# A change to a kernel

A Trainium2 kernel in raw Bass. Each change is traced through the code before it is run; then its result is given, and at the end why.

## The inputs

From the reference program:

~~~python
kernel_name = 'mk_macaron_d1_jaxref_r4_7a5e9a'
_drawn_inputs = setup_inputs
def setup_inputs(seed: int=0):
    np.random.seed(seed)
    _w = jnp.asarray
    def _L0_attn_setup():
        import jax, jax.numpy as jnp
        import numpy as np
        DIM = 256
        NUM_HEADS = 16
        DIM_HEAD = DIM // NUM_HEADS
        def _softmax(logits, axis=-1):
            logits = logits - jnp.max(logits, axis=axis, keepdims=True)
            e = jnp.exp(logits)
            return e / jnp.sum(e, axis=axis, keepdims=True)
        key = jax.random.key(seed)
        kx, kq, kk, kv, ko = jax.random.split(key, 5)
        s = 1.0 / np.sqrt(DIM)
        return {'x': jax.random.normal(kx, (4, 512, DIM), dtype=jnp.float32), 'Wq': jax.random.uniform(kq, (DIM, DIM), jnp.float32, -s, s), 'Wk': jax.random.uniform(kk, (DIM, DIM), jnp.float32, -s, s), 'Wv': jax.random.uniform(kv, (DIM, DIM), jnp.float32, -s, s), 'Wo': jax.random.uniform(ko, (DIM, DIM), jnp.float32, -s, s)}
    _L0_attn_in = _L0_attn_setup()
    def _L0_ffn_setup():
        import jax, jax.numpy as jnp
        import numpy as np
        BLOCK = 16
        _GRID = jnp.array([0.0, 0.5, 1.0, 1.5, 2.0, 3.0, 4.0, 6.0], dtype=jnp.float32)
        _MID = jnp.array([0.25, 0.75, 1.25, 1.75, 2.5, 3.5, 5.0], dtype=jnp.float32)
        def fp4_quant_dequant(x):
            shape = x.shape
            xb = x.reshape(shape[:-1] + (shape[-1] // BLOCK, BLOCK))
            scale = jnp.max(jnp.abs(xb), axis=-1, keepdims=True) / 6.0
            scale = jnp.maximum(scale, jnp.float32(1e-12))
            xn = xb / scale
            idx = jnp.searchsorted(_MID, jnp.abs(xn))
            q = _GRID[idx] * jnp.sign(xn) * scale
            return q.reshape(shape)
        def fp4_linear(x, w):
            xq = fp4_quant_dequant(x)
            wq = fp4_quant_dequant(w)
            return jnp.einsum('bsk,nk->bsn', xq, wq)
        key = jax.random.key(seed)
        k1, k2, k3, k4 = jax.random.split(key, 4)
        H, I = (256, 704)
        x = jax.random.normal(k1, (4, 1024, H), dtype=jnp.float32)
        w_gate = jax.random.normal(k2, (I, H), dtype=jnp.float32) * 0.02
        w_up = jax.random.normal(k3, (I, H), dtype=jnp.float32) * 0.02
        w_down = jax.random.normal(k4, (H, I), dtype=jnp.float32) * 0.02
        return {'x': x, 'w_gate': w_gate, 'w_up': w_up, 'w_down': w_down}
    _L0_ffn_in = _L0_ffn_setup()
    _d = {'L0_attn_x': _L0_attn_in['x'], 'L0_attn_Wq': _L0_attn_in['Wq'], 'L0_attn_Wk': _L0_attn_in['Wk'], 'L0_attn_Wv': _L0_attn_in['Wv'], 'L0_attn_Wo': _L0_attn_in['Wo'], 'L0_ffn_w_gate': _L0_ffn_in['w_gate'], 'L0_ffn_w_up': _L0_ffn_in['w_up'], 'L0_ffn_w_down': _L0_ffn_in['w_down']}
    _x0 = _d['L0_attn_x']
    _d['L0_attn_x'] = jax.random.normal(jax.random.fold_in(jax.random.key(seed), 1), (8, 1024, 256), dtype=_x0.dtype)
    del _x0
    return _d
def setup_inputs(seed=0):
    import zlib
    import numpy as np
    out = dict(_drawn_inputs(seed))
    spreads = {}
    factors = {'L0_attn_Wq': 5.036, 'L0_attn_Wk': 4.892}
    for name, (base, spread) in spreads.items():
        noise = np.random.default_rng([zlib.crc32(name.encode()), seed]).standard_normal(out[name].shape)
        drawn = base * np.exp(spread * noise) if base else spread * noise
        out[name] = jnp.asarray(drawn.astype(out[name].dtype))
    for name, factor in factors.items():
        out[name] = (out[name] * factor).astype(out[name].dtype)
    return out
~~~

## The kernel

This version passes the check below. Parts that the changes do not touch are left out, as marked.

~~~python
import numpy as np
import concourse.bass as bass
from concourse import mybir
from contextlib import ExitStack
F32 = mybir.dt.float32
BF16 = mybir.dt.bfloat16
F32R = mybir.dt.float32r
U32 = mybir.dt.uint32
ALU = mybir.AluOpType
ACT = mybir.ActivationFunctionType
AX = mybir.AxisListType
P = 128
BATCH, SEQ, DIM = 8, 1024, 256
HIDDEN = 704
# ... lines 15 to 18 left out
KD = DIM // P
KH = -(-HIDDEN // P)
LAST_H = HIDDEN - (KH - 1) * P
BLK = 16
NB_D, NB_H = DIM // BLK, HIDDEN // BLK
# ... lines 24 to 28 left out
MAGIC_SCALE = float(2 ** 22)
MAGIC_FLOOR = 1.5 * MAGIC_SCALE
# ... lines 31 to 42 left out
def blocks(ap):
    return ap.rearrange("p (b i) -> p b i", i=BLK)
def spread(ap, n=BLK):
    return ap.unsqueeze(2).broadcast_to([ap.shape[0], ap.shape[1], n])
def passes(a, b):
    return (a[0], b[0]), (a[0], b[1]), (a[1], b[0])
def build(nc, x_in, wq_in, wk_in, wv_in, wo_in, wg_in, wu_in, wd_in, y_out):
    V, S, G, T = nc.vector, nc.scalar, nc.gpsimd, nc.tensor
    top = ExitStack()
    with top:
        def sem(name):
            return top.enter_context(nc.semaphore(name))
        def sb(ctx, name, shape, dt):
            return ctx.enter_context(nc.sbuf_tensor(name, shape, dt))
        gu_ps = top.enter_context(nc.psum_tensor("gu_ps", [P, 3, CHUNK], F32))
        xd_ps = top.enter_context(nc.psum_tensor("xd_ps", [P, CHUNK], F32))
        hT_ps = top.enter_context(nc.psum_tensor("hT_ps", [P, 2, CHUNK], F32))
        av_ps = top.enter_context(nc.psum_tensor("av_ps", [P, 2, CHUNK], F32))
        bank = [gu_ps[:, 0, :], gu_ps[:, 1, :], gu_ps[:, 2, :], xd_ps[:, :]]
        wide = [hT_ps[:, :, :], av_ps[:, :, :]]
        xs = sb(top, "xs", [P, TILES, DIM], F32)
        def split_weight(ctx, name, shape):
            return [sb(ctx, f"{name}_{part}", shape, F32R) for part in ("hi", "lo")]
# ... lines 66 to 72 stand in the diff
        ident_bf = sb(top, "ident_bf", [P, P], BF16)
        mask_qk = sb(top, "mask_qk", [P, CHUNK], F32)
        mask_kq = sb(top, "mask_kq", [P, P], BF16)
        minus_half = sb(top, "minus_half", [P, 4], F32)
        eps_tile = sb(top, "eps_tile", [P, 4], F32)
        def group_buffers(ctx, r):
            return (sb(ctx, f"q_stack{r}", [P, GROUP, SEQ], BF16), sb(ctx, f"k_stack{r}", [P, GROUP, SEQ], BF16),
                    sb(ctx, f"v_group{r}", [P, SEQ_TILES, GROUP, VCOLS], F32))
        ring = [group_buffers(top, 0)]
        until_qkv = top.enter_context(ExitStack())
        wqkvT = split_weight(until_qkv, "wqkvT", [P, 3, KD, DIM])
        qk_parts = [nc.dram_tensor(f"{n}_parts", [3, DIM, ROWS], BF16, kind="Internal").ap() for n in "qk"]
        v_ones = nc.dram_tensor("v_ones", [TILES, P, HEADS, VCOLS], F32, kind="Internal").ap()
        max_rows = nc.dram_tensor("max_rows", [BATCH * GROUPS, 2, GROUP * SEQ], BF16, kind="Internal").ap()
        attn_rows = nc.dram_tensor("attn_rows", [ROWS, DIM], F32, kind="Internal").ap()
# ... lines 88 to 90 left out
        with ExitStack() as ctx:
            raw = [sb(ctx, "raw_gate", [P, KH, DIM], F32), sb(ctx, "raw_up", [P, KH, DIM], F32),
                   sb(ctx, "raw_down", [P, KD, KH * P], F32)]
            raw_qkvo = sb(ctx, "raw_qkvo", [P, 4, KD, DIM], F32)
            WN = KH * DIM
            amax, neg_scale, dscale, rec = (sb(ctx, f"w_{n}", [P, 3, WN // BLK], F32)
                                            for n in ("amax", "neg_scale", "dscale", "rec"))
            vv = sb(ctx, "w_v", [P, 3, WN], F32)
            mm = sb(ctx, "w_magic", [P, WN], F32)
            uu = sb(ctx, "w_u", [P, WN], F32)
            zeroed, consts, negated, w_step, w_rec, w_over, w_fp4, w_ready, w_tp, w_hi, w_rest, w_lo = (
# ... lines 102 to 128 left out
            fours = [turns[i:i + 4] for i in range(0, len(turns), 4)]
            def place(q, slot, cols, rows):
                return bank[q % W_BANKS][0:cols, slot * P:slot * P + rows]
            with nc.Block() as block:
                @block.sync
                def _(sp):
                    sp.wait_ge(zeroed, 1)
                    for w, src in enumerate((wg_in, wu_in)):
# ... lines 137 to 139 left out
                        sp.dma_start(raw[w][0:LAST_H, KH - 1, :], src[full:HIDDEN, :]).then_inc(w_loaded[w], 16)
                    down = wd_in.rearrange("(o p) n -> p o n", p=P)
                    sp.dma_start(raw[2][:, :, 0:HIDDEN], down).then_inc(w_loaded[2], 16)
                    sp.dma_start(raw[2][:, :, HIDDEN:KH * P], down[:, :, (KH - 1) * P:HIDDEN]).then_inc(w_loaded[2], 16)
# ... lines 144 to 150 left out
                def _(pool):
                    G.memset(ident[:], 0.0).then_inc(consts, 1)
                    G.memset(mask_qk[:], 0.0).then_inc(consts, 1)
                    G.memset(mask_kq[:], 0.0).then_inc(consts, 1)
                    G.memset(minus_half[:], -0.5).then_inc(consts, 1)
                    G.memset(eps_tile[:], EPS).then_inc(consts, 1)
                    pool.wait_ge(consts, 5)
                    G.affine_select(out=ident[:], in_=ident[:], compare_op=ALU.not_equal, fill=1.0, base=0,
                                    pattern=[[-1, P]], channel_multiplier=1).then_inc(consts, 1)
                    G.affine_select(out=mask_qk[:], in_=mask_qk[:], compare_op=ALU.is_ge, fill=MASKED, base=CHUNK - P,
                                    pattern=[[-1, CHUNK]], channel_multiplier=1).then_inc(consts, 1)
                    G.affine_select(out=mask_kq[:], in_=mask_kq[:], compare_op=ALU.is_ge, fill=MASKED, base=0,
                                    pattern=[[1, P]], channel_multiplier=-1).then_inc(consts, 1)
                    pool.wait_ge(consts, 6)
                    G.tensor_copy(ident_bf[:], ident[:]).then_inc(consts, 1)
                    def over_scale(w):
                        n = sizes[w]
                        pool.wait_ge(w_rec, w + 1)
                        G.tensor_tensor(blocks(vv[:, w, :n]), blocks(flat_raw[w]), spread(rec[:, w, :n // BLK]),
                                        ALU.mult).then_inc(w_over, 1)
                    def times_scale(w):
                        n = sizes[w]
                        pool.wait_ge(w_fp4, w + 1)
                        G.tensor_tensor(blocks(flat_raw[w]), blocks(vv[:, w, :n]), spread(neg_scale[:, w, :n // BLK]),
                                        ALU.mult).then_inc(w_ready, 1)
                    over_scale(0)
                    over_scale(1)
                    times_scale(0)
                    over_scale(2)
                    times_scale(1)
# ... lines 181 to 186 stand in the diff
                    V.tensor_scalar(neg_ident[:], ident[:], -1.0, None, ALU.mult).then_inc(negated, 1)
                    steps = 0
                    def scale(w):
                        nonlocal steps
                        nb = sizes[w] // BLK
                        dve.wait_ge(w_loaded[w], 32)
                        V.tensor_reduce(amax[:, w, :nb], blocks(flat_raw[w]), AX.X, ALU.max,
                                        apply_absolute_value=True).then_inc(w_step, 1)
                        dve.wait_ge(w_step, steps + 1)
                        V.tensor_scalar(dscale[:, w, :nb], amax[:, w, :nb], TIE_DOWN / 6.0, SCALE_MIN * TIE_DOWN,
                                        ALU.mult, ALU.max).then_inc(w_step, 1)
                        V.tensor_scalar(neg_scale[:, w, :nb], amax[:, w, :nb], -1.0 / 6.0, -SCALE_MIN, ALU.mult,
                                        ALU.min).then_inc(w_step, 1)
                        dve.wait_ge(w_step, steps + 3)
                        V.reciprocal(rec[:, w, :nb], dscale[:, w, :nb]).then_inc(w_rec, 1)
                        steps += 3
                    def fp4(w):
# ... lines 204 to 206 left out
                        V.tensor_scalar(m.bitcast(U32), v.bitcast(U32), EXPONENT_BITS, HALF_MANTISSA,
                                        ALU.bitwise_and, ALU.bitwise_or).then_inc(w_step, 1)
                        dve.wait_ge(w_step, steps + 1)
                        V.tensor_scalar(m, m, 1.5, MAGIC_SCALE, ALU.max, ALU.mult).then_inc(w_step, 1)
                        dve.wait_ge(w_step, steps + 2)
                        V.tensor_tensor(u, m, v, ALU.add).then_inc(w_step, 1)
                        dve.wait_ge(w_step, steps + 3)
                        V.tensor_tensor(v, m, u, ALU.subtract).then_inc(w_fp4, 1)
# ... lines 215 to 223 left out
                def _(pe):
                    pe.wait_ge(consts, 9)
                    def transposes(q):
# ... lines 227 to 231 left out
                        if q >= W_BANKS:
                            pe.wait_ge(w_lo, q - W_BANKS + 1)
                        for slot, (_, src, _, cols, rows, _) in enumerate(fours[q]):
                            last = T.matmul(place(q, slot, cols, rows), src, ident[0:rows, 0:rows], is_transpose=True,
                                            start=slot == 0, stop=True, skip_group_check=True)
                        last.then_inc(w_tp, 1)
                    def less_high(q):
                        pe.wait_ge(w_hi, q + 1)
                        for slot, (_, _, dst, cols, rows, _) in enumerate(fours[q]):
                            last = T.matmul(place(q, slot, cols, rows), neg_ident[0:cols, 0:cols], dst[0], start=False,
                                            stop=True, skip_group_check=True)
                        last.then_inc(w_rest, 1)
                    pe.wait_ge(negated, 1)
                    for q in range(len(fours)):
# ... lines 246 to 248 left out
                    less_high(len(fours) - 1)
                @block.scalar
                def _(act):
                    def copy(q, part, ready, copied):
                        act.wait_ge(ready, q + 1)
                        for slot, (_, _, dst, cols, rows, low) in enumerate(fours[q]):
                            last = S.copy(dst[part], place(q, slot, cols, rows)[low if part else slice(0, cols), :])
                        last.then_inc(copied, 1)
                    for q in range(len(fours)):
                        copy(q, 0, w_tp, w_hi)
# ... lines 259 to 264 stand in the diff
        def output_projection(ctx):
            s = out_sem
            CT = CHUNK // P
            CHUNKS = ROWS // CHUNK
            attn_in = sb(ctx, "out_a", [P, A_RING, CT, DIM], F32)
            aT = [sb(ctx, f"out_aT_{part}", [P, 2, KD, CHUNK], F32R) for part in ("hi", "lo")]
            aT_ps = wide
            proj_ps = (bank[0:2], bank[2:4])
            def done(eng, name, c):
                if isinstance(c, int) and c < 0:
                    return
                eng.wait_ge(s[name], c + 1)
# ... lines 277 to 297 left out
            def tensor(pe, part):
# ... lines 299 to 319 left out
                if part == 2:
                    done(pe, "resid", CHUNKS - 1)
            def scalar(act, part):
                def step(c, r, turn):
                    if has(c + 1):
# ... lines 325 to 327 left out
                        for k in range(KD):
                            last = S.copy(aT[0][:, buf, k, :], aT_ps[buf][:, k, :])
                        last.then_inc(s["aT_hi"], 1)
                chunks(act, step, part)
            def vector(dve, part):
                def step(c, r, turn):
                    if has(c + 1):
                        buf = (r + 1) % 2
                        done(dve, "aT_hi", c + 1)
                        for k in range(KD):
                            last = V.tensor_tensor(aT[1][:, buf, k, :], aT_ps[buf][:, k, :],
                                                   aT[0][:, buf, k, :].bitcast(F32), ALU.subtract)
                        last.then_inc(s["aT_lo"], 1)
                    if has(c):
                        done(dve, "proj", c)
                        for u in range(2):
                            rows = xs[:, bass.ds(c * CT + 2 * u, 2), :].rearrange("p t c -> p (t c)")
                            last = V.tensor_tensor(rows, proj_ps[r % 2][u][:, :], rows, ALU.add)
                        last.then_inc(s["resid"], 1)
                chunks(dve, step, part)
# ... lines 348 to 354 stand in the diff
            s = ffn_sem
            AHEAD, BEHIND = 6, 3
            BOTH = ("dscale", "nscale", "rec")
            with ExitStack() as ctx:
                begin = begin(ctx) if begin else {}
                end = end or {}
                def tmp(name, shape, dt=F32):
                    return sb(ctx, f"ffn{phase}_{name}", shape, dt)
                NB = NB_H + NB_D
                OF_H, OF_Z = slice(0, NB_H), slice(NB_H, NB)
                stats, aggr, eps_var, rstd, shift = (tmp("stats", [P, 6]), tmp("aggr", [P, 2]), tmp("eps_var", [P, 1]),
                                                     tmp("rstd", [P, 1]), tmp("shift", [P, 1]))
                u_z, g_z, xq = (tmp(n, [P, DIM]) for n in ("u_z", "g_z", "xq"))
                z, v_z = (tmp(n, [P, 2, DIM]) for n in ("z", "v_z"))
                silu, h, u_h, g_h = (tmp(n, [P, HIDDEN]) for n in ("silu", "h", "u_h", "g_h"))
                hq = tmp("hq", [P, KH * P])
                v_h = tmp("v_h", [P, 2, HIDDEN])
                amax, dscale, rec = (tmp(n, [P, NB]) for n in ("amax", "dscale", "rec"))
                nscale = tmp("nscale", [P, 2, NB])
                xT = [tmp(f"xT_{part}", [P, 2, KD * P], F32R) for part in ("hi", "lo")]
                hT = [tmp(f"hT_{part}", [P, KH * P], F32R) for part in ("hi", "lo")]
                gu_flat = gu_ps[:, :, :].rearrange("p a c -> p (a c)")
                gate_ps, up_ps = gu_flat[:, 0:HIDDEN], gu_flat[:, HIDDEN:2 * HIDDEN]
                av_flat = av_ps[:, :, :].rearrange("p a c -> p (a c)")
# ... lines 379 to 385 stand in the diff
                def ok(i):
                    return not isinstance(i, int) or 0 <= i < TILES
                def done(eng, name, i):
                    before = (base + 1) if name not in BOTH else phase * (TILES + 4) + 5
                    if isinstance(i, int):
                        i = min(i, TILES - 1)
                        if i + before <= 0:
                            return
                    eng.wait_ge(s[name], i + before)
# ... lines 395 to 407 left out
                    for i in range(last, TILES + BEHIND):
                        step(i, i % 2)
                        if name in end and i in (TILES - 2, TILES):
                            if name == "tensor" and i == TILES:
                                done(eng, "h", TILES - 1)
                            c = -2 if i < TILES else -1
                            end[name](eng, c, c % 2, c // 2)
                with nc.Block() as block:
# ... lines 416 to 440 stand in the diff
                                                       in1=x_tile(i - 3), op0=ALU.mult,
                                                       op1=ALU.add).then_inc(s["resid"], 1)
                            if ok(i) or ok(i + 4):
                                of = slice(0 if ok(i) else NB_H, NB if ok(i + 4) else NB_H)
                                done(dve, "dscale", i)
                                done(dve, "v_h", i - 1)
# ... lines 447 to 461 stand in the diff
                                                       op0=ALU.max, op1=ALU.subtract).then_inc(s["g_h"], 1)
                            if ok(i + 3):
                                done(dve, "u_z", i + 3)
# ... lines 465 to 479 stand in the diff
                                    dve.wait_ge(x_loaded[b], 16)
                            elif (i + AHEAD) % SEQ_TILES == 0:
                                dve.wait_ge(x_loaded[(i + AHEAD) // SEQ_TILES], 16)
                        steps("vector", dve, step, other_batches if phase == 0 else None)
# ... lines 484 to 489 stand in the diff
                                done(pool, "amax_h", i)
                                done(pool, "rec", i - 1)
# ... lines 492 to 497 stand in the diff
                                G.tensor_scalar(nscale[:, par, of], amax[:, of], -1.0 / 6.0, -SCALE_MIN,
                                                ALU.mult, ALU.min).then_inc(s["nscale"], 1)
                            if ok(i):
                                done(pool, "u_h", i - 2)
# ... lines 502 to 557 stand in the diff
                                S.activation(silu[:], gate_ps, ACT.Silu).then_inc(s["silu"], 1)
                            if ok(i - 1):
                                done(act, "g_h", i - 2)
                                done(act, "g_z", i + 2)
                                done(act, "v_h", i - 1)
                                S.activation(av_h.bitcast(F32R), v_h[:, 1 - par, :], ACT.Abs,
                                             scale=MAGIC_SCALE).then_inc(s["av_h"], 1)
                            if ok(i + 3):
                                done(act, "g_h", i - 2)
                                done(act, "g_z", i + 2)
# ... lines 568 to 573 stand in the diff
                        def up_project(n, buf):
                            cols = GU_BANKS[n]
                            for k in range(KD):
                                for m, (x, w) in enumerate(passes(xT, wguT)):
                                    last = T.matmul(gu_ps[:, n, 0:cols.stop - cols.start], x[:, buf, k * P:(k + 1) * P],
                                                    w[:, k, cols], start=k == 0 and m == 0, stop=k == KD - 1 and m == 2)
                            return last
                        def step(i, par):
                            if ok(i):
                                done(pe, "xT_lo", i)
                                done(pe, "silu", i - 1)
                                up_project(0, par)
                            if ok(i + 1):
                                done(pe, "resid", i - 4)
                                done(pe, "xT_lo", i)
                                done(pe, "xq", i + 1)
                                for k in range(KD):
# ... lines 591 to 602 stand in the diff
                                up_project(2, par).then_inc(s["up"], 1)
                            if ok(i - 3):
                                done(pe, "resid", i - 4)
                                done(pe, "xT_hi", i + 1)
                                done(pe, "xT_lo", i + 1)
                                done(pe, "hT_lo", i - 3)
                                for k in range(KH - 1):
                                    for n, (x, w) in enumerate(passes(hT, wdT)):
# ... lines 611 to 618 stand in the diff
                                for k in range(KH):
                                    last = T.matmul(hT_flat[:, k * P:(k + 1) * P], hq[:, k * P:(k + 1) * P], ident[:],
                                                    is_transpose=True, start=k % 4 == 0, stop=True, skip_group_check=True)
                                last.then_inc(s["hT"], 1)
                        steps("tensor", pe, step)
                    if store:
                        @block.sync
                        def _(sp):
# ... lines 627 to 629 left out
                            with sp.Fori(0, TILES // 2) as it:
                                sp.wait_ge(s["resid"], it * 2 + (base + 2))
                                sp.dma_start(y_view[:, bass.ds(it * 2, 2), :],
                                             xs[:, bass.ds(it * 2, 2), :]).then_inc(s["stored"], 16)
                            sp.wait_ge(s["stored"], 16 * (TILES // 2))
        att_sem = {n: sem(f"att_{n}") for n in
                   ("cleared smax reduced mx mT m_hi m_lo m_stored scoresA scoresB probsA probsB diag taken causal pv "
                    "o_sb oT rl ao filled").split()}
# ... lines 638 to 641 left out
        def fill(sp, b, g):
            r = g % RING
            qs, ks, vs = ring[r]
            cols = bass.ds(b * SEQ, SEQ)
            q, k = (p[:, g * GROUP * DH:(g + 1) * GROUP * DH, cols].rearrange("a (h d) t -> a d h t", d=DH)
                    for p in qk_parts)
            at = 0
            for part, times in ((0, 3), (1, 2), (2, 1)):
                for n in range(times):
                    sp.dma_start(qs[at:at + DH, :, :], q[part]).then_inc(stack_loaded[r], 16)
                    sp.dma_start(ks[at:at + DH, :, :], k[n]).then_inc(stack_loaded[r], 16)
# ... lines 653 to 660 left out
        CT = CHUNK // P
# ... lines 662 to 664 left out
        stats = sb(until_qkv, "qkv_stats", [P, CT, 6], F32)
        aggr = sb(until_qkv, "qkv_aggr", [P, CT, 2], F32)
        eps_var = sb(until_qkv, "qkv_eps_var", [P, CT], F32)
        rstd = sb(until_qkv, "qkv_rstd", [P, CT], F32)
# ... lines 669 to 683 left out
        def qkv_vector(dve, c, par, turn):
            s = qkv_sem
            parts, rest = (out_buffers.get(n) for n in ("parts", "rest"))
            def rests(js):
                for j in js:
                    qkv_part_done(dve, "lo", c - 2, j, 4)
                    qkv_part_done(dve, "hi", c, j, 4)
                    V.tensor_tensor(rest[:, par, j, :], qk_ps[j][:, :], parts[:, par, j, 0, :],
                                    ALU.subtract).then_inc(s["rest"], 1)
            if has_chunk(c + 2):
# ... lines 694 to 696 left out
                last.then_inc(s["stats"], 1)
# ... lines 698 to 700 left out
            if has_chunk(c + 2):
                for t in range(CT):
                    last = V.bn_aggr(aggr[:, t, :], stats[:, t, :])
                last.then_inc(s["aggr"], 1)
# ... lines 705 to 721 left out
        def qkv_gpsimd(pool, c, par, turn):
            s = qkv_sem
            parts, rest = (out_buffers.get(n) for n in ("parts", "rest"))
            if has_chunk(c + 2):
                qkv_done(pool, "aggr", c + 2)
                G.tensor_tensor(eps_var[:], aggr[:, :, 1:2].rearrange("p t o -> p (t o)"),
                                eps_tile[:, :], ALU.add).then_inc(s["eps"], 1)
                qkv_done(pool, "z", c + 1)
                qkv_done(pool, "eps", c + 2)
                G.tensor_tensor(rstd[:], eps_var[:], minus_half[:, 0:CT],
                                ALU.pow).then_inc(s["rstd"], 1)
            if has_chunk(c):
                for j in range(4):
                    qkv_part_done(pool, "mid", c, j, 4)
                    G.tensor_tensor(parts[:, par, j, 2, :], rest[:, par, j, :], parts[:, par, j, 1, :],
                                    ALU.subtract).then_inc(s["lo"], 1)
# ... lines 738 to 772 left out
        def qkv_scalar(act, c, par, turn):
            s = qkv_sem
            parts, rest, vst = (out_buffers.get(n) for n in ("parts", "rest", "vst"))
            def highs(js):
                for j in js:
                    qkv_part_done(act, "qk", c, j, 4)
                    S.copy(parts[:, par, j, 0, :], qk_ps[j][:, :]).then_inc(s["hi"], 1)
# ... lines 780 to 789 left out
            if has_chunk(c):
                for j in range(2):
                    qkv_part_done(act, "rest", c, j, 4)
                    S.copy(parts[:, par, j, 1, :], rest[:, par, j, :]).then_inc(s["mid"], 1)
                highs((2, 3))
                for j in range(2, 4):
                    qkv_part_done(act, "rest", c, j, 4)
                    S.copy(parts[:, par, j, 1, :], rest[:, par, j, :]).then_inc(s["mid"], 1)
# ... lines 798 to 807 left out
        def project_qkv():
            s = qkv_sem
            with ExitStack() as ctx:
# ... lines 811 to 826 left out
                with nc.Block() as block:
                    @block.vector
                    def _(dve):
                        V.memset(vst[:, :, :, :, DH:VCOLS], 1.0).then_inc(s["ones"], 1)
# ... lines 831 to 862 left out
        def attention():
# ... lines 864 to 909 left out
            with ExitStack() as ctx:
# ... lines 911 to 945 left out
                with nc.Block() as block:
# ... lines 947 to 986 left out
                    def _(pe):
# ... lines 988 to 1019 left out
                        def turn_max(b, g, ps):
                            once(pe, "mx", b * GROUPS + g, 1)
                            T.transpose(ps[0:GROUP * SEQ_TILES, 0:P], row_max[:], ident[:]).then_inc(s["mT"], 1)
                        def score_head(b, g, i, pair, e):
# ... lines 1024 to 1032 left out
                            if t >= 4 * j and i not in DIAG:
                                mm = T.matmul(scores[pair][:, e, 0:P], ident_bf[:], mask_kq[:], start=False, stop=True,
                                              skip_group_check=True)
# ... lines 1036 to 1104 left out
                    def _(act):
                        act.wait_ge(s["cleared"], 2)
                        def m_hi(b, g, ps):
# ... lines 1108 to 1111 left out
                            S.copy(mT[:, 0, :], ps[0:GROUP * SEQ_TILES, 0:P]).then_inc(s["m_hi"], 1)
                        def copy_out(b, g, j):
# ... lines 1114 to 1116 left out
                            S.copy(o_sb[:], o_ps[:, :]).then_inc(s["o_sb"], 1)
                        m_hi(0, 0, turn_ps[first_bank_of["turn_max", 0]])
                        def group(b, g, last):
                            n = b * GROUPS + g
                            prev, nxt = before(b, g), later(b, g, 1, last)
                            for i, w in enumerate(widths):
                                diag = DIAG.index(i) if i in DIAG else None
                                for pair, (sc, pr) in enumerate(pairs):
# ... lines 1125 to 1131 left out
                                    if w > first:
                                        S.activation(probs[:, pair, i % 2, :, first:w], scores[pair][:, :, first:w],
                                                     ACT.Exp, scale=DH ** -0.5).then_inc(s[pr], 1)
                                if diag is not None:
                                    for pair in range(2):
                                        once(act, "causal", n * (2 * len(DIAG)), 2 * diag + pair + 1)
                                        S.activation(probs[:, pair, i % 2, :, 0:P], diag_scores[:, pair, diag % 2, :, :],
                                                     ACT.Exp, scale=DH ** -0.5).then_inc(s["diag"], 1)
# ... lines 1140 to 1148 left out
                    def _(pool):
                        for r in range(RING):
                            if r == 2:
                                qkv_stored(pool)
                            G.memset(ring[r][1][STACK:STACK_MAX, :, :], -1.0).then_inc(s["filled"], 1)
# ... lines 1154 to 1168 left out
                    def _(dve):
                        V.memset(part_max[:], MASKED).then_inc(s["cleared"], 1)
                        V.memset(o_ps[:, :], 0.0).then_inc(s["cleared"], 1)
# ... lines 1172 to 1190 left out
                        def finish_max(b, g):
# ... lines 1192 to 1194 left out
                            V.tensor_reduce(row_max[:], part_max[:, :, :, :].rearrange("p h t c -> p (h t) c"),
                                            AX.X, ALU.max).then_inc(s["mx"], 1)
                        def m_lo(b, g, ps):
                            n = b * GROUPS + g
                            once(dve, "m_hi", n, 1)
                            V.tensor_tensor(mT[:, 1, :], ps[0:GROUP * SEQ_TILES, 0:P], mT[:, 0, :],
                                            ALU.subtract).then_inc(s["m_lo"], 1)
# ... lines 1202 to 1209 left out
                        def divide(b, g, j):
# ... lines 1211 to 1214 left out
                            V.tensor_tensor(ao[:, j, :, :].rearrange("p t (h d) -> p t h d", h=GROUP),
                                            sums(j)[:, :, :, 0:DH],
                                            rl[:, :, :].unsqueeze(3).broadcast_to([P, 4, GROUP, DH]),
                                            ALU.mult).then_inc(s["ao"], 1)
# ... lines 1219 to 1270 left out
~~~

## The check

Each version is built for the chip and then run in the instruction-level simulator with its race detector on. The run must end, and the outputs must be finite and agree with the reference within bounds. A version can fail by a data race, a semaphore race, a deadlock, NaN or inf, wrong values, a read of memory that it has not written, or a refusal by the build. The simulator fills memory that was never written with NaN and refuses most reads of bytes that still belong to an earlier tile.

## Change 1, to the kernel above

~~~diff
--- before.py
+++ after.py
@@ -66,7 +66,7 @@
         wguT = split_weight(top, "wguT", [P, KD, 2 * HIDDEN])
         wdT = split_weight(top, "wdT", [P, KH - 1, DIM])
         assert 2 * LAST_H == P
-        wdT_last = sb(top, "wdT_last", [P, DIM], F32R)
+        wdT_last, wdT_last_hi = (sb(top, n, [P, DIM], F32R) for n in ("wdT_last", "wdT_last_hi"))
         woT = split_weight(top, "woT", [P, KD, DIM])
         ident = sb(top, "ident", [P, P], F32)
         neg_ident = sb(top, "neg_ident", [P, P], F32R)
@@ -181,6 +181,7 @@
                     times_scale(2)
                 @block.vector
                 def _(dve):
+                    V.memset(wdT_last_hi[LAST_H:P, :].bitcast(F32), 0.0)
                     V.memset(raw[0][:, KH - 1, :], 0.0)
                     V.memset(raw[1][:, KH - 1, :], 0.0).then_inc(zeroed, 1)
                     dve.wait_ge(consts, 6)
@@ -259,6 +260,8 @@
                         if q:
                             copy(q - 1, 1, w_rest, w_lo)
                     copy(len(fours) - 1, 1, w_rest, w_lo)
+                    act.wait_ge(w_lo, len(fours))
+                    S.copy(wdT_last_hi[0:LAST_H, :], wdT_last[0:LAST_H, :].bitcast(F32))
         out_sem = {n: sem(f"out_{n}") for n in "aT aT_hi aT_lo proj resid".split()}
         A_RING = 4
         a_loaded = [sem(f"a_loaded{i}") for i in range(A_RING)]
@@ -348,7 +351,7 @@
                 done(dve, "resid", CHUNKS - 5 + 2 * part)
             return {"sync": sync, "tensor": tensor, "scalar": scalar, "vector": vector}
         names = ("stats aggr eps rstd shift z amax_z amax_h dscale nscale rec v_h v_z av_h av_z u_h u_z g_h g_z hq xq "
-                 "xT xT_hi xT_lo gate up silu h hT hT_hi hT_rest hT_lo down resid stored").split()
+                 "xT xT_hi xT_lo gate up silu h hT hT_hi hT_lo down resid stored").split()
         ffn_sem = {n: sem(f"ffn_{n}") for n in names}
         def feed_forward(phase, store, begin=None, end=None):
             base = phase * TILES
@@ -379,7 +382,6 @@
                 av_h, av_z = av_flat[:, 0:HIDDEN], av_flat[:, HIDDEN:HIDDEN + DIM]
                 hT_flat = hT_ps[:, :, :].rearrange("p a c -> p (a c)")[:, 0:KH * P]
                 xT_ps, down_ps = xd_ps[:, 0:DIM], xd_ps[:, DIM:2 * DIM]
-                HT_BANKS = [(0, slice(0, 4 * P)), (1, slice(4 * P, 6 * P))]
                 GU_BANKS = [slice(a, min(a + CHUNK, 2 * HIDDEN)) for a in range(0, 2 * HIDDEN, CHUNK)]
                 def x_tile(i):
                     return flat(xs[:, bass.ds(i, 1), :])
@@ -416,25 +418,39 @@
                     @block.vector
                     def _(dve):
                         def step(i, par):
+                            if ok(i - 3):
+                                done(dve, "hT_hi", i - 3)
+                                done(dve, "down", i - 4)
+                                V.tensor_tensor(hT[1][:], hT_flat, hT[0][:].bitcast(F32),
+                                                ALU.subtract).then_inc(s["hT_lo"], 1)
+                            if ok(i + 6):
+                                done(dve, "aggr", i + 5)
+                                V.bn_stats(stats[:], x_tile(i + 6)).then_inc(s["stats"], 1)
                             if ok(i):
                                 done(dve, "silu", i)
                                 done(dve, "up", i)
                                 done(dve, "v_h", i - 1)
                                 V.tensor_tensor(h[:], silu[:], up_ps, ALU.mult).then_inc(s["h"], 1)
-                            if ok(i + 6):
-                                done(dve, "aggr", i + 5)
-                                V.bn_stats(stats[:], x_tile(i + 6)).then_inc(s["stats"], 1)
+                            if ok(i + 4):
+                                done(dve, "z", i + 4)
+                                done(dve, "nscale", i - 1)
+                                V.tensor_reduce(amax[:, OF_Z], blocks(z[:, par, :]), AX.X, ALU.max,
+                                                apply_absolute_value=True).then_inc(s["amax_z"], 1)
                             if ok(i):
                                 done(dve, "h", i)
                                 done(dve, "nscale", i - 1)
-                            if ok(i + 6):
-                                done(dve, "stats", i + 6)
-                                done(dve, "shift", i + 5)
-                            if ok(i):
                                 V.tensor_reduce(amax[:, OF_H], blocks(h[:]), AX.X, ALU.max,
                                                 apply_absolute_value=True).then_inc(s["amax_h"], 1)
-                            if ok(i + 6):
-                                V.bn_aggr(aggr[:], stats[:]).then_inc(s["aggr"], 1)
+                            if ok(i + 3):
+                                done(dve, "av_h", i - 1)
+                                done(dve, "av_z", i + 3)
+                                V.scalar_tensor_tensor(out=u_z[:], in0=av_z, scalar=MAGIC_FLOOR, in1=v_z[:, 1 - par, :],
+                                                       op0=ALU.max, op1=ALU.add).then_inc(s["u_z"], 1)
+                            if ok(i - 1):
+                                done(dve, "av_h", i - 1)
+                                done(dve, "av_z", i + 3)
+                                V.scalar_tensor_tensor(out=u_h[:], in0=av_h, scalar=MAGIC_FLOOR, in1=v_h[:, 1 - par, :],
+                                                       op0=ALU.max, op1=ALU.add).then_inc(s["u_h"], 1)
                             if ok(i - 3):
                                 done(dve, "down", i - 3)
                                 V.scalar_tensor_tensor(out=x_tile(i - 3), in0=down_ps, scalar=0.5,
@@ -447,15 +463,6 @@
                                 done(dve, "v_z", i + 3)
                                 V.reciprocal(rec[:, of], dscale[:, of]).then_inc(s["rec"], 1)
                             if ok(i - 1):
-                                done(dve, "av_h", i - 1)
-                                done(dve, "av_z", i + 3)
-                                V.scalar_tensor_tensor(out=u_h[:], in0=av_h, scalar=MAGIC_FLOOR, in1=v_h[:, 1 - par, :],
-                                                       op0=ALU.max, op1=ALU.add).then_inc(s["u_h"], 1)
-                            if ok(i + 3):
-                                done(dve, "av_z", i + 3)
-                                V.scalar_tensor_tensor(out=u_z[:], in0=av_z, scalar=MAGIC_FLOOR, in1=v_z[:, 1 - par, :],
-                                                       op0=ALU.max, op1=ALU.add).then_inc(s["u_z"], 1)
-                            if ok(i - 1):
                                 done(dve, "u_h", i - 1)
                                 done(dve, "hq", i - 2)
                                 V.scalar_tensor_tensor(out=g_h[:], in0=av_h, scalar=MAGIC_FLOOR, in1=u_h[:],
@@ -465,15 +472,15 @@
                                 done(dve, "xq", i + 2)
                                 V.scalar_tensor_tensor(out=g_z[:], in0=av_z, scalar=MAGIC_FLOOR, in1=u_z[:],
                                                        op0=ALU.max, op1=ALU.subtract).then_inc(s["g_z"], 1)
+                            if ok(i + 6):
+                                done(dve, "stats", i + 6)
+                                done(dve, "shift", i + 5)
                             if ok(i + 2):
                                 done(dve, "xT_hi", i + 2)
                                 V.tensor_tensor(xT[1][:, par, :], xT_ps, xT[0][:, par, :].bitcast(F32),
                                                 ALU.subtract).then_inc(s["xT_lo"], 1)
-                            if ok(i + 5):
-                                done(dve, "z", i + 5)
-                                done(dve, "nscale", i)
-                                V.tensor_reduce(amax[:, OF_Z], blocks(z[:, 1 - par, :]), AX.X, ALU.max,
-                                                apply_absolute_value=True).then_inc(s["amax_z"], 1)
+                            if ok(i + 6):
+                                V.bn_aggr(aggr[:], stats[:]).then_inc(s["aggr"], 1)
                         def other_batches(i):
                             if i is None:
                                 for b in range(2, BATCH):
@@ -484,6 +491,27 @@
                     @block.gpsimd
                     def _(pool):
                         def step(i, par):
+                            if ok(i - 2):
+                                done(pool, "hT", i - 3)
+                                done(pool, "g_h", i - 2)
+                                for to, of in ((0, 0), (HIDDEN, HIDDEN - LAST_H)):
+                                    n = min(HIDDEN, KH * P - to)
+                                    last = G.tensor_tensor(blocks(hq[:, to:to + n]), blocks(g_h[:, of:of + n]),
+                                                           spread(nscale[:, par, of // BLK:(of + n) // BLK]), ALU.mult)
+                                last.then_inc(s["hq"], 1)
+                            if ok(i + 2):
+                                done(pool, "xT", i + 1)
+                                done(pool, "g_z", i + 2)
+                                G.tensor_tensor(blocks(xq[:]), blocks(g_z[:]), spread(nscale[:, par, OF_Z]),
+                                                ALU.mult).then_inc(s["xq"], 1)
+                            if ok(i + 5):
+                                done(pool, "aggr", i + 5)
+                                done(pool, "z", i + 4)
+                                G.tensor_tensor(eps_var[:], aggr[:, 1:2], eps_tile[:, 0:1],
+                                                ALU.add).then_inc(s["eps"], 1)
+                                done(pool, "eps", i + 5)
+                                G.tensor_tensor(rstd[:], eps_var[:], minus_half[:, 0:1],
+                                                ALU.pow).then_inc(s["rstd"], 1)
                             if ok(i) or ok(i + 4):
                                 of = slice(0 if ok(i) else NB_H, NB if ok(i + 4) else NB_H)
                                 done(pool, "amax_z", i + 4)
@@ -492,6 +520,17 @@
                                 pool.nop(nofuse=True)
                                 G.tensor_scalar(dscale[:, of], amax[:, of], TIE_DOWN / 6.0, SCALE_MIN * TIE_DOWN,
                                                 ALU.mult, ALU.max).then_inc(s["dscale"], 1)
+                            if ok(i + 5):
+                                done(pool, "rstd", i + 5)
+                                pool.nop(nofuse=True)
+                                G.tensor_scalar(shift[:], aggr[:, 0:1], rstd[:], -1.0, ALU.mult,
+                                                ALU.mult).then_inc(s["shift"], 1)
+                            if ok(i + 4):
+                                done(pool, "u_z", i + 2)
+                                done(pool, "rec", i)
+                                G.tensor_tensor(blocks(v_z[:, par, :]), blocks(z[:, par, :]), spread(rec[:, OF_Z]),
+                                                ALU.mult).then_inc(s["v_z"], 1)
+                            if ok(i) or ok(i + 4):
                                 done(pool, "hq", i - 2)
                                 done(pool, "xq", i + 2)
                                 pool.nop(nofuse=True)
@@ -502,56 +541,10 @@
                                 done(pool, "rec", i)
                                 G.tensor_tensor(blocks(v_h[:, par, :]), blocks(h[:]), spread(rec[:, OF_H]),
                                                 ALU.mult).then_inc(s["v_h"], 1)
-                            if ok(i - 1):
-                                done(pool, "hT", i - 2)
-                                done(pool, "g_h", i - 1)
-                                for to, of in ((0, 0), (HIDDEN, HIDDEN - LAST_H)):
-                                    n = min(HIDDEN, KH * P - to)
-                                    last = G.tensor_tensor(blocks(hq[:, to:to + n]), blocks(g_h[:, of:of + n]),
-                                                           spread(nscale[:, 1 - par, of // BLK:(of + n) // BLK]), ALU.mult)
-                                last.then_inc(s["hq"], 1)
-                            if ok(i + 4):
-                                done(pool, "u_z", i + 2)
-                                done(pool, "rec", i)
-                                G.tensor_tensor(blocks(v_z[:, par, :]), blocks(z[:, par, :]), spread(rec[:, OF_Z]),
-                                                ALU.mult).then_inc(s["v_z"], 1)
-                            if ok(i + 3):
-                                done(pool, "xT", i + 2)
-                                done(pool, "g_z", i + 3)
-                                G.tensor_tensor(blocks(xq[:]), blocks(g_z[:]), spread(nscale[:, 1 - par, OF_Z]),
-                                                ALU.mult).then_inc(s["xq"], 1)
-                            if ok(i + 6):
-                                done(pool, "aggr", i + 6)
-                                G.tensor_tensor(eps_var[:], aggr[:, 1:2], eps_tile[:, 0:1],
-                                                ALU.add).then_inc(s["eps"], 1)
-                                done(pool, "z", i + 5)
-                                done(pool, "eps", i + 6)
-                                G.tensor_tensor(rstd[:], eps_var[:], minus_half[:, 0:1],
-                                                ALU.pow).then_inc(s["rstd"], 1)
-                                done(pool, "rstd", i + 6)
-                                pool.nop(nofuse=True)
-                                G.tensor_scalar(shift[:], aggr[:, 0:1], rstd[:], -1.0, ALU.mult,
-                                                ALU.mult).then_inc(s["shift"], 1)
                         steps("gpsimd", pool, step)
                     @block.scalar
                     def _(act):
                         def step(i, par):
-                            if ok(i - 3):
-                                done(act, "down", i - 4)
-                                done(act, "hT", i - 3)
-                                S.copy(hT[0][:], hT_flat).then_inc(s["hT_hi"], 1)
-                            if ok(i + 5):
-                                done(act, "v_z", i + 3)
-                                done(act, "shift", i + 5)
-                                S.activation(z[:, 1 - par, :], x_tile(i + 5), ACT.Identity, bias=shift[:],
-                                             scale=rstd[:]).then_inc(s["z"], 1)
-                            if ok(i + 1):
-                                done(act, "up", i - 1)
-                                done(act, "xT", i + 1)
-                                S.copy(xT[0][:, 1 - par, :], xT_ps).then_inc(s["xT_hi"], 1)
-                            if ok(i - 3):
-                                done(act, "hT_rest", i - 3)
-                                S.copy(hT[1][:], hT_flat).then_inc(s["hT_lo"], 1)
                             if ok(i):
                                 done(act, "h", i - 1)
                                 done(act, "gate", i)
@@ -568,6 +561,20 @@
                                 done(act, "v_z", i + 3)
                                 S.activation(av_z.bitcast(F32R), v_z[:, 1 - par, :], ACT.Abs,
                                              scale=MAGIC_SCALE).then_inc(s["av_z"], 1)
+                            if ok(i + 5):
+                                done(act, "v_z", i + 3)
+                                done(act, "shift", i + 5)
+                                S.activation(z[:, 1 - par, :], x_tile(i + 5), ACT.Identity, bias=shift[:],
+                                             scale=rstd[:]).then_inc(s["z"], 1)
+                            if ok(i + 2):
+                                done(act, "up", i)
+                                done(act, "xT", i + 2)
+                                S.copy(xT[0][:, par, :], xT_ps).then_inc(s["xT_hi"], 1)
+                            if ok(i - 2):
+                                done(act, "down", i - 3)
+                                done(act, "hT_lo", i - 3)
+                                done(act, "hT", i - 2)
+                                S.copy(hT[0][:], hT_flat).then_inc(s["hT_hi"], 1)
                         steps("scalar", act, step)
                     @block.tensor
                     def _(pe):
@@ -591,12 +598,6 @@
                                     last = T.transpose(xT_ps[:, k * P:(k + 1) * P], xq[:, k * P:(k + 1) * P],
                                                        ident[:])
                                 last.then_inc(s["xT"], 1)
-                            if ok(i - 3):
-                                done(pe, "hT_hi", i - 3)
-                                for at, cols in HT_BANKS:
-                                    last = T.matmul(hT_flat[:, cols], neg_ident[:], hT[0][:, cols], start=False,
-                                                    stop=True, skip_group_check=True)
-                                last.then_inc(s["hT_rest"], 1)
                             if ok(i):
                                 done(pe, "h", i - 1)
                                 up_project(1, par).then_inc(s["gate"], 1)
@@ -611,8 +612,8 @@
                                         T.matmul(down_ps, x[:, k * P:(k + 1) * P], w[:, k, :],
                                                  start=k == 0 and n == 0, stop=False)
                                 T.matmul(down_ps, hT[0][:, (KH - 1) * P:KH * P], wdT_last[:, :], start=False, stop=False)
-                                T.matmul(down_ps, hT[1][0:LAST_H, (KH - 1) * P:KH * P],
-                                         wdT_last[0:LAST_H, :], start=False, stop=True).then_inc(s["down"], 1)
+                                T.matmul(down_ps, hT[1][:, (KH - 1) * P:KH * P], wdT_last_hi[:, :], start=False,
+                                         stop=True).then_inc(s["down"], 1)
                             if ok(i - 2):
                                 done(pe, "hT_lo", i - 3)
                                 done(pe, "hq", i - 2)
~~~

### Trace

**1. Inventory.**
- New `wdT_last_hi`, [P, DIM] F32R, 1024 B per partition.
- Vector memset of its rows 64..127; Scalar copy of rows 0..63 behind `w_lo`.
- `hT_rest` and `HT_BANKS` leave.
- Vector step: `hT_lo` is now a subtract. `amax_z` handles tile i+4 instead of i+5. `u_z`, `u_h` and `bn_aggr` move.
- Pool step: `hq` for i-2, `xq` for i+2, and `eps/rstd/shift` for i+5; `v_z` moves.
- Scalar step: `xT_hi` for i+2, `hT_hi` for i-2; the `hT_lo` copy is gone.
- PE step: the neg_ident pass is gone, and the last down matmul takes 128 rows with `wdT_last_hi`.

**2. Space.** Growth is 1 KiB. With CHUNK 512, GROUP 4 and VCOLS 17 assumed, the weight block has about 138944 B of top and qkv tensors plus 61952 B of its own, 200896 B in all, against about 212992 B usable. The q/k/v projection's total cannot be formed, because its buffers are left out.

**3. Are the bytes of `wdT_last_hi` written and right?** The memset covers 64..127 and `S.copy(wdT_last_hi[0:LAST_H, :], ...)` covers 0..63. `act.wait_ge(w_lo, len(fours))` follows the last low copy, and ScalarE is a strict FIFO, so every weight copy has finished. Neither new write increments anything. The readers are in a later `nc.Block()`, as are the FFN readers of `wdT`, which no FFN line guards by `w_lo`. The memset is followed on Vector by work that does increment.

Values: `hq` columns 704..767 repeat 640..703, so `hT[1]` rows 64..127 of the last block repeat rows 0..63. They meet zeros. Rows 0..63 give low × high, as the old 64-row matmul did. All 128 rows of `hT[1]` are finite, since they come from the full `hT_flat`.

**4. Are the operands legal?** The memset writes zeros through an F32 view of an F32R tile, and zero is the same in both. Whether the builder wants every F32R matmul operand written as F32R is not shown; this stays a residual risk. The `hT_lo` subtract has one PSUM and one SBUF input and an F32R output, the form `xT_lo` has.

**5. hT buffers and banks, by hand at i=10.**
- PE: `hT(8)` waits `hT_lo(7)` and `hq(8)`.
- Scalar: `hT_hi(8)` waits `down(7)`, `hT_lo(7)`, `hT(8)`.
- Vector at i=11: `hT_lo(8)` waits `hT_hi(8)`, `down(7)`.
- PE at i=11: `down(8)` waits `hT_lo(8)`, then `hT(9)` also waits `hT_lo(8)`.

So in both hT banks the order is PE write, Scalar read, Vector read, PE write, with a wait at each join. `hT[0]` is rewritten only after `down` and `hT_lo` have read it, `hT[1]` only after `down`.

**6. Bank of `xd_ps`, where even two reads collide.** `xT(i+2)` is transposed in PE step i+1, after `resid(i-3)` and `xT_lo(i+1)`. Scalar reads it for `xT_hi(i+2)`, then Vector for `xT_lo(i+2)`. `down(i-2)`, also in PE step i+1, waits for tile `(i+1)+1`, that is `xT_lo(i+2)`; then Vector reads `resid(i-2)`. It is one chain. SBUF `xT[0][:, par, :]` held tile i; `done(act, "up", i)` frees it, and `xT_lo` inherits that through `xT_hi`.

**7. av banks.** `av_h(i-1)` waits `g_h(i-2)` and `g_z(i+2)`, Vector's last reads. `u_z(i+3)` could be read while Scalar still writes `av_h`, which shares bank 1. Both Vector blocks wait for `av_h(i-1)` and `av_z(i+3)`, so no pair is open. The gu banks keep their waits: bank 0 behind `silu(i-1)`, banks 1 and 2 behind `h(i-1)`.

**8. Parities on Pool.** At i=10, `hq(8)` reads `nscale[:, 0]`, written in step 8. `xq(12)` reads the same slot's OF_Z half, written in step 8 as tile 8+4. Step 10 overwrites slot 0 only after `done(pool, "hq", i - 2)` and `done(pool, "xq", i + 2)`. At the ends, `xq(0)` at i=-2 has scales from step -6+4=-2... that sum is wrong: tile 0's z scales come from step -4, slot 0, and i=-2 has par 0. `xq(63)` at i=61 uses step 59, and `hq(63)` at i=65 uses step 63; both exist and have slot 1.

**9. Single buffers.**
- `amax` z half: `amax_z(i+4)` waits `nscale(i-1)`.
- `z[:, 1-par]` gets i+5 after `v_z(i+3)`, which followed `rec(i-1)` and so `amax_z(i+3)`.
- `v_z[par]` gets i+4 after `u_z(i+2)`.
- `rstd` and `shift` get i+5 after `z(i+4)`; `aggr` gets i+6 after `shift(i+5)`; `stats` waits `aggr(i+5)`.
- `u_h` and `u_z` are rewritten after the previous `g_h` and `g_z`, through av.
- `rec` waits `v_h(i-1)` and `v_z(i+3)`.

Pool reads what it wrote itself (`eps`, `rstd`) behind explicit waits.

**10. Is there a cycle?** The suspicious wait is Scalar step i on `xT(i+2)`, produced in PE step i+1. PE must pass `silu(i)` (Scalar, earlier in step i), `xT_lo(i+1)` (Vector i-1), `resid(i-3)` (Vector i, before its `xT_lo`) and `xq(i+2)` (Pool i, second block). PE must also finish step i: `down(i-3)` needs `hT_lo(i-3)`, first in Vector step i; `hT(i-2)` needs `hq(i-2)`, first in Pool step i. Pool's `dscale` needs `amax_h(i)`, hence `up(i)`, whose PE waits are on step i-1 products. Vector's `rec` needs `dscale`; Pool's `v_z` needs `rec`; `bn_aggr(i+6)` needs `shift(i+5)`, issued after `dscale`. Every edge points backward.

**11. First and last trips.** The deepest lookahead is still i+6 and the deepest lag i-3, so AHEAD and BEHIND fit. At i=-6 only `bn_stats(0)` and `bn_aggr(0)` run; at i=-5 Pool makes `shift(0)` and Scalar `z(0)`; at i=-4 `amax_z(0)`. In phase 0, `nscale(-5)` needs 0 and returns. At i=66 Vector does `hT_lo(63)`, PE `down(63)`, Vector `resid(63)`. `hT_hi(63)` ran at i=65.

**12. Interleaved work of the other phases.** Lines 395 to 407 are left out. Scalar now meets `xT(0)` in step -2 instead of -1; a projection part placed between those steps could block. But Vector's `xT_lo(0)` stood in step -2 before and needed PE step -1, so such a placement would already have stopped Vector, if hooks stand alike on all engines. At the tail, PE's hook after step TILES waits only `h(TILES-1)` while hT transposes continue in step TILES+1, which points to banks other than hT. The hook's own bank choice is not printed.

**13. Weighing.** No open access and no cycle was found. The riskiest new access is Vector's read of `hT_ps` between Scalar's read and PE's next transposes. `done(dve, "hT_hi", i - 3)` and `done(pe, "hT_lo", i - 3)` close it. What remains is the builder's view of the F32 memset, the unseen space total and the hidden hooks. The forecast is a pass.

Verdict before the run: it passes the check (chance of passing: 82 in 100).

### Result

The version passed the check. It also gave the right result on a Trainium2 chip.

## Why change 1 passed

A near version read memory that it had not written, or went out of bounds:

~~~text
RuntimeError: Attempt to read data for sbuf tensor wdT_last_hi (id: 12) accessed memory that's uninitialized
~~~

From that version to this one:

~~~diff
--- before.py
+++ after.py
@@ -182,4 +182,5 @@
                 @block.vector
                 def _(dve):
+                    V.memset(wdT_last_hi[LAST_H:P, :].bitcast(F32), 0.0)
                     V.memset(raw[0][:, KH - 1, :], 0.0)
                     V.memset(raw[1][:, KH - 1, :], 0.0).then_inc(zeroed, 1)
@@ -260,4 +261,6 @@
                             copy(q - 1, 1, w_rest, w_lo)
                     copy(len(fours) - 1, 1, w_rest, w_lo)
+                    act.wait_ge(w_lo, len(fours))
+                    S.copy(wdT_last_hi[0:LAST_H, :], wdT_last[0:LAST_H, :].bitcast(F32))
         out_sem = {n: sem(f"out_{n}") for n in "aT aT_hi aT_lo proj resid".split()}
         A_RING = 4
~~~

The riskiest edit is the last `down_ps` matmul. It now reads all 128 rows of `wdT_last_hi`, a tensor that did not exist before, where the old one read `wdT_last[0:LAST_H, :]`.

Two lines fill it. `V.memset(wdT_last_hi[LAST_H:P, :].bitcast(F32), 0.0)` gives rows 64 to 127. `S.copy(wdT_last_hi[0:LAST_H, :], ...)`, behind `act.wait_ge(w_lo, len(fours))`, gives rows 0 to 63. Together they cover exactly the rows read, in an earlier `nc.Block()` than the reader.

The near version lacks both lines, and its run stops on "sbuf tensor wdT_last_hi" being "uninitialized". The message names the tensor, not the instruction; likely it is that matmul, the only printed reader. A version with only one of the two lines is not run.

The zeros also keep the value right. `hq` columns 704 to 767 repeat 640 to 703, so rows 64 to 127 of `hT[1]`'s last block repeat rows 0 to 63 and must meet zero. The deciding rule, that the bytes such a matmul reads must be written first, comes from the checker's message.

The reordered FFN steps hold on their waits: `done(act, "hT", i - 2)`, `done(dve, "hT_hi", i - 3)` and `done(pe, "hT_lo", i - 3)` keep Scalar, Vector and PE apart on the `hT_ps` banks, which the PSUM page requires per bank and quadrant.

The trace in hindsight. The forecast was right. Step 3 decided it: it split `wdT_last_hi` into 64 zeroed rows and 64 copied rows and matched them to the new 128-row read; step 5 did the same for the `hT_ps` order. Recounted: no step's conclusion is false, but step 7 names its hazard the wrong way round. Scalar writes `av_z(i+3)` after `av_h(i-1)`, so `u_z(i+3)`, which needs `av_z(i+3)`, cannot meet that write. The pair to close is Vector's read for `u_h(i-1)` against Scalar's write of `av_z(i+3)`, and `done(dve, "av_z", i + 3)` closes it. Step 2 assumed `CHUNK`, `GROUP` and `VCOLS` from lines left out, step 3 relied on an unseen layout of `wdT_last`, and step 12 guessed at the hooks in lines left out. The pass settles for this version that the F32 memset of an F32R tile is accepted, that the space suffices and that no hook blocks. The chip run gave the right result as well.

To carry over. When a change adds a separate weight tile and widens a matmul from 64 to 128 rows, list which instruction writes each half before the first read, and check that the added rows meet zeros where the other operand holds repeated data.
